# A change to a kernel

A Trainium2 kernel in raw Bass. Each change is traced through the code before it is run; then its result is given, and at the end why.

## The inputs

The reference program's inputs, by name, type and shape:

~~~text
L0_attn_hidden_states: float32 [8, 512, 128]
L0_attn_attention_mask: float32 [4, 128]
L0_attn_rel_embeddings: float32 [64, 128]
L0_attn_Wq: float32 [128, 128]
L0_attn_bq: float32 [128]
L0_attn_Wk: float32 [128, 128]
L0_attn_bk: float32 [128]
L0_attn_Wv: float32 [128, 128]
L0_attn_bv: float32 [128]
L0_attn_Wo: float32 [128, 128]
L0_attn_bo: float32 [128]
L0_attn_ln_scale: float32 [128]
L0_attn_ln_bias: float32 [128]
L0_ffn_weight: float32 [128, 128]
L1_attn_Wz_f: float32 [128, 128]
L1_attn_bz_f: float32 [128]
L1_attn_Wh_f: float32 [128, 128]
L1_attn_bh_f: float32 [128]
L1_attn_Wz_b: float32 [128, 128]
L1_attn_bz_b: float32 [128]
L1_attn_Wh_b: float32 [128, 128]
L1_attn_bh_b: float32 [128]
L1_attn_W_out: float32 [256, 128]
L1_attn_b_out: float32 [128]
L1_ffn_w_router: float32 [128, 8]
L1_ffn_wi: float32 [8, 128, 512]
L1_ffn_wo: float32 [8, 512, 128]
L2_attn_context: float32 [2, 256, 96]
L2_attn_Wq: float32 [128, 1024]
L2_attn_Wk: float32 [96, 1024]
L2_attn_Wv: float32 [96, 1024]
L2_attn_Wout: float32 [1024, 128]
L2_attn_bout: float32 [128]
L2_ffn_W_r: float32 [128, 128]
L2_ffn_W_k: float32 [128, 128]
L2_ffn_W_v: float32 [128, 128]
L2_ffn_mu_r: float32 [128]
L2_ffn_mu_k: float32 [128]
L3_attn_qkv_w: float32 [384, 128]
L3_attn_qkv_b: float32 [384]
L3_attn_kn_g: float32 [8]
L3_attn_kn_b: float32 [8]
L3_attn_vn_g: float32 [8]
L3_attn_vn_b: float32 [8]
L3_attn_temperature: float32 [16, 1, 1]
L3_attn_attn_bias: float32 [16, 8, 8]
L3_attn_p1_w: float32 [128, 128]
L3_attn_p1_b: float32 [128]
L3_attn_p2_w: float32 [128, 128]
L3_attn_p2_b: float32 [128]
L3_ffn_norm_g: float32 [128]
L3_ffn_norm_b: float32 [128]
L3_ffn_slot_g: float32 [128]
L3_ffn_slot_b: float32 [128]
L3_ffn_scale: float32 [1]
L3_ffn_slot_embeds: float32 [16, 64, 128]
L3_ffn_Wg: float32 [16, 128, 256]
L3_ffn_bg: float32 [16, 256]
L3_ffn_Wu: float32 [16, 128, 256]
L3_ffn_bu: float32 [16, 256]
L3_ffn_Wd: float32 [16, 256, 128]
L3_ffn_bd: float32 [16, 128]
~~~

## The kernel

This version passes the check below. Parts that the changes do not touch are left out, as marked.

~~~python
import numpy as np
from contextlib import ExitStack
import concourse.bass as bass
from concourse import mybir
F32 = mybir.dt.float32
F32R = mybir.dt.float32r
BF = mybir.dt.bfloat16
ACT = mybir.ActivationFunctionType
ALU = mybir.AluOpType
AX = mybir.AxisListType
NB, NT, NH = 8, 32, 16
SEQ = 512
NBH = NB * NH
SLOTS = 6
FRAME_D = (0, 576, 256, 832)
ROW_D = 4 * 128 + 64
ROW = ROW_D + FRAME_D[3] + 192
BACK_D = ROW_D - 64
BACK = BACK_D + FRAME_D[3] + 192
# ... lines 20 to 33 left out
def constants():
# ... lines 35 to 46 left out
    bc, bd = buckets(47, 48), buckets(17, 16)
# ... lines 48 to 59 left out
    c["rev"] = np.tile(np.arange(8, 0, -1).astype(np.float32)[None, :], (128, 1))
# ... lines 61 to 72 left out
    def wait_ge(self, sem, value):
        if value > self.seen.get(sem.name, 0):
            self.seen[sem.name] = value
            self.e.wait_ge(sem, value)
    def step(self, ins):
        self.n += 1
        ins.then_inc(self.own, 1)
    def settle(self):
        self.wait_ge(self.own, self.n)
class Arena:
    def __init__(self, nc, ar, at):
        self.nc, self.ar, self.at, self.top, self.n = nc, ar, at, 0, 0
# ... lines 85 to 90 left out
    def take(self, *dims, rows=128):
        n = int(np.prod(dims))
        ap = self.ar[0:rows, self.top:self.top + n]
        self.top += -(-n // 8) * 8
        assert self.top <= self.ar.shape[1], self.top
        return self.view(ap, dims)
# ... lines 97 to 105 left out
def bc(ap, shape):
    return ap.to_broadcast(shape)
# ... lines 108 to 113 left out
def mm(pe, out, lhsT, rhs, start, stop):
    return pe.e.matmul(out, lhsT, rhs, start=start, stop=stop)
# ... lines 116 to 119 left out
def act(ac, out, in_, func, bias=0.0, scale=1.0, accum=None):
    return ac.e.activation(out, in_, func, bias=bias, scale=scale, accum_out=accum)
def copy(ac, out, in_):
    return ac.e.activation(out, in_, ACT.Copy, bias=0.0, scale=1.0)
def ts(en, out, in0, s1, s2, op0, op1=None):
    if op1 is None:
        return en.e.tensor_scalar(out, in0, s1, None, op0)
    return en.e.tensor_scalar(out, in0, s1, s2, op0, op1)
def tt(en, out, in0, in1, op):
    return en.e.tensor_tensor(out, in0, in1, op)
def stt(dv, out, in0, s, in1, op0, op1):
    return dv.e.scalar_tensor_tensor(out, in0, s, in1, op0, op1)
def red(dv, out, in_, op):
    return dv.e.tensor_reduce(out, in_, AX.X, op)
def minus_max(dv, out, in_):
    return dv.e.tensor_reduce(out, in_, AX.X, ALU.max, negate=True)
def stats(dv, mv, st, src):
    n = src.shape[1]
    for i in range(n):
        dv.step(dv.e.bn_stats(st[:, i, :], src[:, i, :]))
# ... lines 140 to 142 left out
def newton(dv, y, v, tmp):
    dv.step(dv.e.reciprocal(y, tmp))
    dv.settle()
    dv.step(tt(dv, tmp, y, y, ALU.mult))
    dv.settle()
    dv.step(tt(dv, tmp, tmp, v, ALU.mult))
    dv.settle()
# ... lines 150 to 155 stand in the diff
        def sem(name):
            return ctx.enter_context(nc.semaphore(name))
        def sb(name, shape):
            return ctx.enter_context(nc.sbuf_tensor(name, shape, F32))
        X = sb("X", [128, NT, 128])
        xn_at = -(-nc.sbuf_base // 32) * 32
        XN = sb("XN", [128, NT, 128])
        xt_at = -(-nc.sbuf_base // 32) * 32
        XT = sb("XT", [128, NT * 128])
        ident192 = sb("ident", [128, 192])
        ident, halves_swapped = ident192[:, 0:128], ident192[:, 64:192]
        NMV, NY = sb("NMV", [128, NT, 2]), sb("NY", [128, NT])
        ar_at = -(-nc.sbuf_base // 32) * 32
        AR = sb("AR", [128, 40624])
        XNr = nc.alloc_sbuf_tensor_at("XNr", [128, NT, 128], F32R, offset=xn_at)
        XTr = nc.alloc_sbuf_tensor_at("XTr", [128, NT * 128], F32R, offset=xt_at)
        PS = ctx.enter_context(nc.psum_tensor("PS", [128, 8, 512], F32))
        scr = nc.dram_tensor("scr", [SLOTS, 128 * ROW], F32, kind="Internal").ap()
        qsc = nc.dram_tensor("qsc", [2 * QSZ], BF, kind="Internal").ap()
        pgd = nc.dram_tensor("pgd", [128, 3, 256], BF, kind="Internal").ap()
# ... lines 176 to 179 left out
        n_v, n_q, n_y, n_xd, n_xp, n_tr, n_xt = (sem("n_" + k) for k in ("v", "q", "y", "xd", "xp", "tr", "xt"))
        def norm_tiles(ar):
            return dict(st=ar.take(NT, 6), mv=ar.take(NT, 2), y=ar.take(NT), v=ar.take(NT), tmp=ar.take(NT))
        def norm_stats(dv, L, t, c, known):
            sl = slice(8 * c, 8 * c + 8)
# ... lines 185 to 188 left out
            ts(dv, t["v"][:, sl], mv[:, sl, 1], 1e-5, None, ALU.add).then_inc(n_v, 1)
        def norm_scale(dv, L, t, c, pool, known):
            sl = slice(8 * c, 8 * c + 8)
            mv = NMV if known else t["mv"]
            dv.wait_ge(n_v, 4 * L + c + 1)
            dv.wait_ge(n_q, 4 * L + c + 1)
            newton(dv, t["y"][:, sl], t["v"][:, sl], t["tmp"][:, sl]).then_inc(n_y, 1)
            dv.wait_ge(n_y, 4 * L + c + 1)
# ... lines 197 to 206 left out
        def norm_po(po, L, t, pool, known):
            mv = NMV if known else t["mv"]
            for c in range(4):
                po.wait_ge(n_y, 4 * L + c + 1)
# ... lines 211 to 213 left out
        def norm_root(ac, L, t, c):
            sl = slice(8 * c, 8 * c + 8)
# ... lines 216 to 220 left out
        def norm_xt1(ac, L, k, bank):
            ac.wait_ge(n_tr, 8 * L + k + 1)
            copy(ac, XT[:, k * 512:k * 512 + 512], PS[:, bank, :]).then_inc(n_xt, 1)
# ... lines 224 to 226 left out
        def norm_tr(pe, L, k, pooled, bank):
            pe.wait_ge(n_xd, 4 * L + k // 2 + 1)
# ... lines 229 to 238 left out
        A0 = Arena(nc, AR, ar_at)
        PTN = 6
        ptb = A0.take(PTN, 4, 512)
        wq, wk, wv, wo, sw = (A0.take(128) for _ in range(5))
        steps, window, bvt = A0.take(2, 128), A0.take(256), A0.take(128)
        colb, pat, mask16, far, gdif = A0.take(2), A0.take(3), A0.take(16), A0.take(2), A0.take(1)
# ... lines 245 to 253 left out
        XF = A0.take(3, 512)
        PARTS = [A0.take16(3, 512) for _ in range(3)]
# ... lines 256 to 266 left out
        PB = [A0.take(512) for _ in range(PBN)]
        TMP = A0.take(2, 4, 128)
        CT = A0.take(4, 4, 4, 8)
        RD = A0.take(4, 4)
        MX = A0.take(8)
        T1 = A0.take(4, 128)
        XR = A0.take(512)
# ... lines 274 to 286 stand in the diff
        pv_mm, os_c = sem("l0_pv"), sem("l0_os")
        m_mm, m_ac, m_dv, sp_a, sp_p = (sem("l0_" + k) for k in ("m_mm", "m_ac", "m_dv", "sp_a", "sp_p"))
        tn_v, tn_q, tn_n, t1_ok = (sem("l0_" + k) for k in ("tn_v", "tn_q", "tn_n", "t1"))
        qw = [sem(f"l0_qw{k}") for k in range(2)]
        opl = [sem(f"l0_opl{k}") for k in range(OPN)]
        opu = [sem(f"l0_opu{k}") for k in range(2)]
# ... lines 293 to 303 stand in the diff
            if 1 <= b < NB:
                uses += [(k, b - 1, 3 if k == "heads" else 0) for k in ("heads", "ct", "mo", "sw") if ENDS[k] == r]
            if 2 <= b < NB and r == ENDS["xt"]:
                uses.append(("xt", b - 2, 0))
            if b + 1 < NB:
                uses += [(k, b + 1, 0) for k, at in AHEAD.items() if r == at]
            if b < NB and r in HEADS:
                uses.append(("heads", b, HEADS.index(r)))
            return uses
        order = [(k, 0, 0) for k in ("q", "k", "far", "g0", "v")]
# ... lines 314 to 316 left out
        number, emptied, n_ac, n_dv = {}, [], 0, 0
        for i, use in enumerate(order):
# ... lines 319 to 329 left out
        def l0_pe(pe):
            pe.wait_ge(ld_id, 16)
            pe.wait_ge(ld_pos, 64)
            mm(pe, PS[0:64, 7, 0:128], relT, wk, True, True).then_inc(set_mm, 1)
            pe.wait_ge(set_dv, 1)
            mm(pe, PS[:, 6, 0:256], posk, oh[:, 0:256], True, True)
            mm(pe, PS[:, 6, 256:258], posk, oh[:, 256:258], True, True).then_inc(set_mm, 1)
# ... lines 337 to 341 left out
            def small_mm(use):
# ... lines 343 to 346 left out
                elif what == "far":
                    pe.wait_ge(*emptied[number["q", b, 0]])
                    pe.wait_ge(*emptied[number["k", b, 0]])
# ... lines 350 to 352 left out
                elif what == "g0":
                    pe.wait_ge(*emptied[number["k", b, 0]])
# ... lines 355 to 475 left out
        def l0_dv(dv):
# ... lines 477 to 510 left out
            def pattern(k):
# ... lines 512 to 514 left out
                if k < 2:
                    ts(dv, flat(OPU[k]), zero, pat[:, 2:3], None, ALU.add).then_inc(op_init, 1)
# ... lines 517 to 524 left out
            def v_out(b):
                dv.wait_ge(m_mm, number["v", b, 0] + 1)
                dv.wait_ge(po_init, VA_0)
                if b >= 2:
                    dv.wait_ge(pv_mm, 4 * (b - 1))
                tt(dv, VA[b % 2][:, :, :, 0:8], PS[:, B_M, :].rearrange("p (q h d) -> p q h d", q=4, h=16),
                   bc(bvt.rearrange("p (h d) -> p h d", h=16).unsqueeze(1), [128, 4, 16, 8]), ALU.add).then_inc(m_dv, 1)
# ... lines 532 to 552 left out
            def most(v):
# ... lines 554 to 557 left out
            def heads_out(b, g):
                ps = PS[:, B_M, :].rearrange("p (q h r) -> p q h r", q=4, h=4)
                dv.wait_ge(m_mm, number["heads", b, g] + 1)
# ... lines 561 to 563 left out
                if b and g == 0:
                    dv.wait_ge(m_mm, number["ct", b - 1, 0] + 1)
                tt(dv, CT[:, :, g, :, :], ps[:, :, :, 0:8], bc(RD.unsqueeze(3), [128, 4, 4, 8]), ALU.mult).then_inc(m_dv, 1)
            def tail(b, k):
                ps, xs = quarters(PS[:, B_M, :]), slice(b * 4, b * 4 + 4)
                if k == 0:
                    dv.wait_ge(m_mm, number["mo", b, 0] + 1)
# ... lines 571 to 578 stand in the diff
                    dv.settle()
                    if b:
                        dv.step(ts(dv, lv[:, 4:8], NMV[:, 4 * b - 4:4 * b, 1], 1e-5, None, ALU.add))
                    ts(dv, lv[:, 0:4], lmv[:, :, 1], 1e-7, None, ALU.add).then_inc(tn_v, 1)
                elif k == 2:
# ... lines 584 to 598 stand in the diff
                                     ALU.subtract, ALU.mult)
                        ins.then_inc(tn_n, 1)
                else:
                    dv.wait_ge(t1_ok, b + 1)
                    stats(dv, NMV[:, xs, :], nst4, X[:, xs, :])
# ... lines 604 to 607 left out
            for u in range(STEPS0 + 1):
# ... lines 609 to 614 left out
                if 0 <= u - 1 < 4 * NBH:
                    most(u - 1)
                if 1 <= b < NB:
                    if r == ENDS["heads"] + 1:
# ... lines 619 to 634 stand in the diff
            copy(ac, PGS[:, 0], PGF).then_inc(set_ac, 1)
            ac.wait_ge(set_dv, 5)
# ... lines 637 to 639 left out
            def xf_out(what, b):
                ps, k = PS[:, B_M, :], ("q", "k", "far", "g0").index(what)
                ac.wait_ge(m_mm, number[what, b, 0] + 1)
# ... lines 643 to 652 left out
            def split_ac(b, k, half):
                n = 64 if k == 2 else 128
                P, x, tmp = PARTS[k][0:n], XF[0:n, k, :], XR[0:n]
                if half == 0:
                    ac.wait_ge(*emptied[number[("q", "k", "far")[k], b, 0]])
# ... lines 658 to 660 left out
                else:
                    ac.wait_ge(sp_p, 6 * b + 2 * k + 1)
                    copy(ac, P[:, 1], tmp).then_inc(sp_a, 1)
# ... lines 664 to 668 left out
            def p_out(v):
                n, ib = divmod(v, 4)
                ac.wait_ge(t_mm, v + 1)
                if n >= PTN:
                    ac.wait_ge(pv_mm, (n - PTN) // 4 + 1)
                copy(ac, ptb[:, n % PTN, :, ib * 128:ib * 128 + 128], quarters(PS[:, 3 + v % 2, :])).then_inc(to_a, 1)
            def os_out(G):
                ac.wait_ge(pv_mm, G + 1)
                if G:
                    ac.wait_ge(m_mm, number["heads", (G - 1) // 4, (G - 1) % 4] + 1)
                copy(ac, OS, PS[:, B_PV, :]).then_inc(os_c, 1)
            def ct_out(b):
# ... lines 681 to 690 stand in the diff
            xf_out("q", 0)
            xf_out("k", 0)
            split_ac(0, 0, 0)
            norm_root(ac, 0, NT0, 1)
            xf_out("far", 0)
            split_ac(0, 0, 1)
            xf_out("g0", 0)
# ... lines 698 to 710 left out
            act(ac, sw, sw, ACT.Sign).then_inc(sgn, 1)
            for u in range(STEPS0 + 1):
# ... lines 713 to 725 left out
                if k == 0 and 0 <= G < 4 * NB:
                    os_out(G)
# ... lines 728 to 742 stand in the diff
                po.wait_ge(sp_a, 6 * b + 2 * k + 1 + half)
                po.wait_ge(sp_p, 6 * b + 2 * k + half)
                if half == 0:
                    if b >= 4:
                        po.wait_ge(m_mm, number["xt", b - 4, 0] + 1)
                    tt(po, tmp, x, P[:, 0], ALU.subtract).then_inc(sp_p, 1)
                else:
                    tt(po, P[:, 2], tmp, P[:, 1], ALU.subtract).then_inc(sp_p, 1)
            def corr(n, x):
                b, h = divmod(n, 16)
                step = G0A[b % 2][:, x, :, h:h + 1]
                po.wait_ge(*emptied[number["g0", b, 0]])
                if n >= 1:
                    po.wait_ge(g_o, 2 * (n - 1) + x + 1)
                tt(po, TMP[:, x], bc(steps[:, x].unsqueeze(1), [128, 4, 128]), bc(step, [128, 4, 128]), ALU.mult).then_inc(p_cr, 1)
            def own_band(n):
# ... lines 759 to 763 left out
                tt(po, W[:, 192:960].rearrange("p (f c) -> p f c", f=3), strided(C[:, 64:192], (128, 3), (1, 256)),
                   bc(window.unsqueeze(1), [128, 3, 256]), ALU.mult).then_inc(p_w, 1)
            def tail(b):
                xs = slice(b * 4, b * 4 + 4)
                po.wait_ge(tn_n, max(1, 2 * b))
                po.wait_ge(ld[0], 13 * 16)
                po.step(tt(po, T1, T1, bc(lnsc.unsqueeze(1), [128, 4, 128]), ALU.mult))
                po.settle()
                po.step(tt(po, T1, T1, bc(lnb.unsqueeze(1), [128, 4, 128]), ALU.add))
# ... lines 773 to 778 stand in the diff
                ts(po, XN[:, i, :], X[:, i, :], NT0["mv"][:, i, 0:1], NT0["y"][:, i:i + 1], ALU.subtract, ALU.mult).then_inc(n_xp, 1)
            norm7(0)
            for k in range(3):
                split(0, k, 0)
                norm7(k + 1)
# ... lines 784 to 790 left out
            for u in range(STEPS0 + 1):
# ... lines 792 to 797 left out
                if ib == 2 and n + 5 < NBH:
                    corr(n + 5, 0)
# ... lines 800 to 808 stand in the diff
            sp.e.dma_start(pgd, PGS).then_inc(pg_w, 16)
            sp.wait_ge(pg_w, 16)
            sp.wait_ge(po_init, PGO_0)
            for k, parts in enumerate(((0, 1, 2, 0, 1, 0), (0, 0, 0, 1, 1, 2))):
                for x, part in enumerate(parts):
                    src = bass.AP(pgd.tensor, part * 256 + k * 128, [[768, 8], [8 * 768, 16], [1, 128]])
                    sp.e.dma_start(PGO[8 * x:8 * x + 8, k], src).then_inc(pg_r, 16)
# ... lines 816 to 858 left out
            def read(n):
# ... lines 860 to 864 left out
                src = bass.AP(scr.tensor, n % SLOTS * 128 * ROW + 64, [[ROW - 1, 128], [1, BACK]])
                sp.e.dma_start(CD[n % 3], src).then_inc(rd[n % 3], 16)
# ... lines 867 to 877 left out
            for dst, name in ((lnsc, "l0_lnsc"), (lnb, "l0_lnb"), (bot, "l0_bot")):
                sp.e.dma_start(dst, a[name]).then_inc(ld[0], 16)
# ... lines 880 to 892 left out
        def after_l0(en):
            en.wait_ge(s_mm, 4 * NBH)
            en.wait_ge(m_mm, len(order))
            en.wait_ge(os_c, 4 * NB)
            en.wait_ge(m_ac, n_ac)
            en.wait_ge(m_dv, n_dv)
            en.wait_ge(tn_q, NB)
# ... lines 900 to 902 left out
            en.wait_ge(to_a, 4 * NBH)
            en.wait_ge(s_ex, 4 * NBH)
# ... lines 905 to 923 stand in the diff
        EO1 = A1.take(4, 8, 128)
        HT = [A1.take(4, 512) for _ in range(2)]
        HT += [quarters(AR[0:128, zg_at:zg_at + 2048])]
        DD = [A1.take(8, 64) for _ in range(5)]
        DR = [A1.rounded(f"DR{k}", 8, 64) for k in range(3)]
        xl1_at = A1.top
        XL1 = A1.rounded("XL1", NT, 128)
        XH1 = XTr[:, :].rearrange("p (a b) -> p a b", b=128)
        CTB = [quarters(t) for t in (*A_, Z_[0])]
        on_po, cx_dv, u_mm, a_ac, g_dv, gz_po, sc_dv, bo_po, so_mm, so_dv = (
            sem("l1_" + k) for k in ("ones", "c1x", "u_mm", "sig", "g_dv", "gz_po", "scan", "bout", "so_mm", "so_dv"))
        rt_mm, rt_dv = (sem("l1_rt_" + k) for k in ("mm", "dv"))
        xh_ac, xl_po, d_dv, di_mm, xin_ac = (sem("l1_" + k) for k in ("xh", "xl", "d", "di_mm", "xin"))
        up_mm, ge_ac, dn_mm, eo_dv = (sem("l1_" + k) for k in ("up_mm", "gelu", "dn_mm", "eo"))
        cd_dv, cd_po, ct_mm, cc_ac, cm_mm, cx1_dv = (sem("l1_" + k) for k in ("cd_dv", "cd_po", "ct_mm", "cc", "cm_mm", "cx"))
# ... lines 939 to 949 stand in the diff
            after_l0(sp)
            for dst, name in ((wi, "wi"), (wo2, "wo2")):
                sp.e.dma_start(dst, a[name]).then_inc(ld[1], 16)
            sp.wait_ge(di_mm, NT)
            for dst, name in ((wkT, "l2_wkT"), (wqT, "l2_wqT"), (wvT, "l2_wvT"), (wout2, "l2_wout"), (ctxT, "ctxT")):
                sp.e.dma_start(dst, a[name]).then_inc(ld_w2, 16)
        def l1_pe(pe, small_mm):
# ... lines 957 to 959 left out
            def tokens(b):
                pe.wait_ge(*(emptied[number["xt", b, 0]] if b < LAST else (m_ac, n_ac + 1)))
            def unit(u):
# ... lines 963 to 967 left out
                mm(pe, PS[:, 2 * u % 4, :], w1[2 * d], xb, True, True).then_inc(u_mm, 1)
                if u >= 2:
                    pe.wait_ge(g_dv, u - 1)
                mm(pe, PS[:, (2 * u + 1) % 4, :], w1[2 * d + 1], xb, True, True).then_inc(u_mm, 1)
            def scan_out(b):
# ... lines 973 to 976 left out
                for q in range(4):
                    sl = slice(q * 128, q * 128 + 128)
# ... lines 979 to 981 left out
            def trail():
                v1, v2 = (E.rearrange("p (b q) e -> p b q e", q=4) for E in (E1, E2))
                pe.wait_ge(rt_dv, 2)
                pe.wait_ge(on_po, 1)
                for k, v in enumerate((v1, v2)):
                    ov = PS[:, 7, 256 * k:256 * k + 256].rearrange("p (b q e) -> p b q e", q=4, e=8)
                    for q in range(4):
                        prev = [(v, j) for j in range(q)] + ([(v1, j) for j in range(4)] if k else [])
                        ins = mm(pe, ov[:, :, q, :], trile, v[:, :, q, :], True, not prev)
                        for x, (pv_, j) in enumerate(prev):
                            ins = mm(pe, ov[:, :, q, :], ones128, pv_[:, :, j, :], False, x == len(prev) - 1)
                ins.then_inc(rt_mm, 1)
            for u in range(16):
                unit(u)
                for what, b, g in (("heads", LAST, 3), ("ct", LAST, 0), ("mo", LAST, 0), ("sw", LAST, 0), ("xt", LAST - 1, 0)):
                    if u == END0[what]:
                        small_mm((what, b, g))
                if u in ROUTER:
# ... lines 1000 to 1006 stand in the diff
                if u == END0["tr7"]:
                    pe.wait_ge(xn_dv, NB)
                    pe.wait_ge(*emptied[number["xt", LAST - 1, 0]])
                    for q in range(4):
                        ins = tr(pe, PS[:, 7, q * 128:q * 128 + 128], XN[:, 4 * LAST + q, :])
                    ins.then_inc(m_mm, 1)
# ... lines 1013 to 1018 left out
            for g in range(8):
# ... lines 1020 to 1022 left out
                for q in range(4):
# ... lines 1024 to 1029 left out
                    mm(pe, ps, XL1[:, i, :], Df, False, q == 3).then_inc(di_mm, 1)
# ... lines 1031 to 1042 left out
            pe.wait_ge(rt_dv, 3)
# ... lines 1044 to 1073 left out
                        ins = tr(pe, PS[:, i % 2, c * 128:c * 128 + 128], Df[:, c * 128:c * 128 + 128])
                    ins.then_inc(ct_mm, 1)
# ... lines 1076 to 1122 stand in the diff
                dv.wait_ge(u_mm, 2 * u + 2)
                dv.wait_ge(a_ac, 3 * u + 3)
                stt(dv, G, PS[:, (2 * u + 1) % 4, :], c1x[:, 2 * d + 1:2 * d + 2], G, ALU.add, ALU.max).then_inc(g_dv, 1)
            def scan(u):
                rv = slice(None, None, -1) if u % 2 else slice(None)
                H = H_[u % 4]
# ... lines 1129 to 1132 left out
                dv.e.tensor_tensor_scan(H if not u % 2 else H[:, :], A_[u % 3][:, rv], G_[u % 3][:, rv], 0.0,
                                        ALU.mult, ALU.add).then_inc(sc_dv, 1)
            def scan_out(b):
                xs = slice(b * 4, b * 4 + 4)
                dv.wait_ge(so_mm, b + 1)
                dv.wait_ge(bo_po, b + 1)
                tt(dv, X[:, xs, :], X[:, xs, :], quarters(PS[:, 4 + b % 2, :]), ALU.add).then_inc(so_dv, 1)
            def normed(b):
                dv.settle()
# ... lines 1142 to 1178 stand in the diff
            for i in range(NT):
                if i >= 3:
                    dv.wait_ge(di_mm, i - 2)
                tt(dv, DR[i % 3], bc(iota.unsqueeze(1), [128, 8, 64]), bc(PRI[:, i, :].unsqueeze(2), [128, 8, 64]),
                   ALU.is_equal).then_inc(d_dv, 1)
            dv.wait_ge(a_ac, 49)
            dv.step(red(dv, s8, PROB, ALU.add))
# ... lines 1186 to 1188 left out
            tt(dv, PROB, PROB, col(s8), ALU.mult).then_inc(rt_dv, 1)
# ... lines 1190 to 1194 left out
            dv.wait_ge(rt_dv, 4)
            for u in range(NT + 5):
                i = u - 5
                if 0 <= i < NT:
                    dv.wait_ge(cm_mm, i + 1)
                    tt(dv, X[:, i, :], X[:, i, :], PS[:, 4 + i % 4, 0:128], ALU.add).then_inc(cx1_dv, 1)
                i = u
                if i < NT:
                    if i >= 5:
                        dv.wait_ge(ct_mm, i - 4)
# ... lines 1205 to 1211 stand in the diff
                d = u % 2
                p0, p1 = PS[:, 2 * u % 4, :], PS[:, (2 * u + 1) % 4, :]
# ... lines 1214 to 1217 left out
                act(ac, A_[u % 3], p0, ACT.Sigmoid, bias=c1x[:, 2 * d:2 * d + 1], scale=-1.0).then_inc(a_ac, 1)
                act(ac, Z_[u % 3], p0, ACT.Sigmoid, bias=c1[:, 2 * d:2 * d + 1]).then_inc(a_ac, 1)
                ac.wait_ge(u_mm, 2 * u + 2)
# ... lines 1221 to 1241 stand in the diff
                    copy(ac, XH1[:, i, :], XN[:, i, :]).then_inc(xh_ac, 1)
                if g:
# ... lines 1244 to 1255 left out
            for i in range(NT):
                ac.wait_ge(ct_mm, i + 1)
# ... lines 1258 to 1273 stand in the diff
                    tt(po, xb, xb, bc(bout.unsqueeze(1), [128, 4, 128]), ALU.add).then_inc(bo_po, 1)
            after_l0(po)
            for i in range(NT):
                po.wait_ge(xh_ac, i + 1)
                tt(po, XL1[:, i, :], XN[:, i, :], XH1[:, i, :].bitcast(F32), ALU.subtract).then_inc(xl_po, 1)
            po.wait_ge(rt_dv, 4)
            for i in range(NT):
                if i >= 5:
                    po.wait_ge(ct_mm, i - 4)
                for e in (1, 5):
                    ins = ts(po, DD[i % 5][:, e, :], iota, PRI[:, i, e:e + 1], PROB[:, i, e:e + 1], ALU.is_equal, ALU.mult)
                ins.then_inc(cd_po, 1)
# ... lines 1286 to 1292 left out
        MH = [A2.rounded(f"MH{k}", 8, 512) for k in range(2)]
        VW = [A2.rounded(f"VW{k}", 4, 8, 128) for k in range(2)]
# ... lines 1295 to 1297 left out
        A2.top = xl1_at
# ... lines 1299 to 1301 left out
        A2.top = base2
        GU = [A2.take(1024, rows=96) for _ in range(2)]
        NT2 = norm_tiles(A2)
        A2.top = base2
# ... lines 1306 to 1327 left out
        for use in order2:
# ... lines 1329 to 1338 left out
        def l2_pe(pe):
# ... lines 1340 to 1361 left out
            def scores(v):
                bh, q = divmod(v, 4)
                b, h = divmod(bh, 8)
                sl = slice((4 * b + q) * 128, (4 * b + q) * 128 + 128)
# ... lines 1366 to 1390 left out
            def misc(what, b):
# ... lines 1392 to 1399 left out
                for q in range(4):
                    sl = slice(q * 128, q * 128 + 128)
# ... lines 1402 to 1420 left out
        def l2_dv(dv):
# ... lines 1422 to 1432 left out
            for b in range(NB):
                sl = slice(b * 512, b * 512 + 512)
# ... lines 1435 to 1448 left out
            def o_out(b):
                xs = slice(b * 4, b * 4 + 4)
# ... lines 1451 to 1459 left out
            def lo(v):
                bh, q = divmod(v, 4)
                sl = slice(q * 128, q * 128 + 128)
# ... lines 1463 to 1471 left out
            def norm(v):
# ... lines 1473 to 1499 left out
        def l2_ac(ac):
# ... lines 1501 to 1505 left out
            for k in range(16):
                h = k // 2
                j, g = divmod(h, 2)
                dst = MH[0][:, h, :] if k % 2 == 0 else VW[0][:, j, 4 * g:4 * g + 4, :].rearrange("p h c -> p (h c)")
# ... lines 1510 to 1512 left out
            for b in range(NB):
                sl = slice(b * 512, b * 512 + 512)
# ... lines 1515 to 1552 left out
        def l2_po(po):
# ... lines 1554 to 1556 left out
            def norm(v):
# ... lines 1558 to 1560 left out
            for u in range(NV2 + 6):
# ... lines 1562 to 1569 left out
                for b in range(NB):
                    xs = slice(b * 4, b * 4 + 4)
# ... lines 1572 to 1601 left out
        A3.top = save3
# ... lines 1603 to 1614 left out
        A3.top = base3
        eo_at = A3.top
        EO = A3.take(8, NB, 128)
        A3.top = eo_at
# ... lines 1619 to 1626 left out
        A3.top = base3
# ... lines 1628 to 1632 left out
        A3.top = slt_at
# ... lines 1634 to 1668 left out
        def l3_pe(pe):
# ... lines 1670 to 1672 left out
            def front(what, b):
                n = cnt_pe[what, b] - 1
                ps = PS[:, f_bank[what, b], :]
                sl = slice(b * SEQ, b * SEQ + SEQ)
# ... lines 1677 to 1708 left out
            def scores(v):
                b, p = divmod(v, 8)
                sl, sp_ = slice(b * SEQ, b * SEQ + SEQ), slice(p * 128, p * 128 + 128)
# ... lines 1712 to 1752 left out
        def l3_dv(dv):
# ... lines 1754 to 1760 left out
            def front(what, b):
                k = b % 2
                xs, src = slice(b * 4, b * 4 + 4), XN[:, 4 * b:4 * b + 4, :]
# ... lines 1764 to 1818 left out
                elif what == "lo":
                    sl = slice(b * SEQ, b * SEQ + SEQ)
# ... lines 1821 to 1840 left out
                else:
                    x = int(what == "slo1")
                    sl = slice(x * 512, x * 512 + 512)
# ... lines 1844 to 1852 left out
            def lo(v):
                g, q = divmod(v, 4)
                sl = slice(q * 128, q * 128 + 128)
# ... lines 1856 to 1864 left out
            def norm(v):
# ... lines 1866 to 1880 left out
        def l3_ac(ac):
# ... lines 1882 to 1886 left out
            def front(what, b):
                sl = slice(b * SEQ, b * SEQ + SEQ)
# ... lines 1889 to 1948 left out
        def l3_po(po):
# ... lines 1950 to 1954 left out
            def front(what, b):
                xs, src = slice(b * 4, b * 4 + 4), XN[:, 4 * b:4 * b + 4, :]
# ... lines 1957 to 2094 left out
        def co_pe(pe):
            def scores(v):
                i, x = divmod(v, 2)
                sl, sx = slice(i * 128, i * 128 + 128), slice(x * 512, x * 512 + 512)
# ... lines 2099 to 2228 left out
        def run_ac(g):
            ac = Engine(g, own["ac"])
            for dst, name in ((wk, "l0_wk"), (bkt, "l0_bkt")):
                ac.e.dma_start(dst, a[name]).then_inc(ld_pos, 16)
            ac.e.dma_start(X[:, :, :], a["x"]).then_inc(ld_x, 16)
            ac.e.dma_start(wo, a["l0_wo"]).then_inc(ld[0], 16)
            l1_ac(ac, *l0_ac(ac))
# ... lines 2236 to 2240 left out
            ex_ac(ac)
            after_experts(ac)
# ... lines 2243 to 2249 stand in the diff
            l3_po(po)
            after_slots(po)
            ex_po(po)
        def run_sp(g):
            sp = Engine(g, own["sp"])
            sp.e.dma_start(ident192[:, :], a["ident"]).then_inc(ld_id, 16)
            for dst, name in ((relT, "relT"), (oh, "oh")):
                sp.e.dma_start(dst, a[name]).then_inc(ld_pos, 16)
            for dst, name in ((wq, "l0_wq"), (colb, "l0_cols"), (mask16, "mask16"), (pat, "pat"), (wv, "l0_wv"), (bvt, "l0_bvt"),
                              (steps, "steps"), (window, "window"), (sw, "l0_sw")):
                sp.e.dma_start(dst, a[name]).then_inc(ld[0], 16)
# ... lines 2261 to 2269 left out
            sp.e.dma_start(out, X[:, :, :]).then_inc(o_st, 16)
# ... lines 2271 to 2339 left out
~~~

## The check

Each version is built for the chip and then run in the instruction-level simulator with its race detector on. The run must end, and the outputs must be finite and agree with the reference within bounds. A version can fail by a data race, a semaphore race, a deadlock, NaN or inf, wrong values, a read of memory that it has not written, or a refusal by the build. The simulator fills memory that was never written with NaN and refuses most reads of bytes that still belong to an earlier tile.

## Change 1, to the kernel above

~~~diff
--- before.py
+++ after.py
@@ -150,6 +150,12 @@
     dv.step(ts(dv, tmp, tmp, -0.5, 1.5, ALU.mult, ALU.add))
     dv.settle()
     return tt(dv, y, y, tmp, ALU.mult)
+def newton3(dv, y, v, tmp):
+    dv.step(stt(dv, y, tmp, -0.5, tmp, ALU.mult, ALU.mult))
+    dv.settle()
+    dv.step(tt(dv, y, y, v, ALU.mult))
+    dv.settle()
+    return stt(dv, y, y, 1.5, tmp, ALU.add, ALU.mult)
 def program(nc, a, out):
     ctx = ExitStack()
     with ctx:
@@ -274,13 +280,14 @@
         CTT = flat(T1)
         nst4 = A0.take(4, 6)
         lst, lmv, ly, lv, ltmp = A0.take(4, 6), A0.take(4, 2), A0.take(8), A0.take(8), A0.take(8)
+        minus_half = A0.take(8)
         NT0 = dict(st=flat(PB[0].rearrange("p (a b) -> p a b", b=1))[:, 0:192].rearrange("p (a b) -> p a b", b=6),
                    mv=PB[1][:, 0:64].rearrange("p (a b) -> p a b", b=2),
                    y=PB[2][:, 0:32], v=PB[2][:, 64:96], tmp=PB[2][:, 128:160])
         B_PV, B_G, B_M = 5, 6, 7
         dv_init, po_init, op_init = sem("dv_init"), sem("po_init"), sem("op_init")
         PT_0, GG_0 = 1, 4
-        PGO_0, VA_0 = 1, 3
+        PGO_0, VA_0, HALF_0 = 1, 3, 4
         sgn, set_mm, set_dv, set_ac, sel_ok, pg_w, pg_r = (sem("set_" + k) for k in ("sgn", "mm", "dv", "ac", "sel", "pgw", "pgr"))
         s_mm, s_ad, s_mx, s_ex, t_mm, to_a = (sem("l0_" + k) for k in ("s_mm", "s_ad", "s_mx", "s_ex", "t_mm", "to_a"))
         g_mm, g_o, p_cr, p_w = (sem("l0_" + k) for k in ("g_mm", "g_o", "p_cr", "p_w"))
@@ -293,11 +300,12 @@
         wr = [sem(f"l0_wr{k}") for k in range(2)]
         rd = [sem(f"l0_rd{k}") for k in range(3)]
         STEPS0 = 4 * NBH + 14
-        AHEAD = {"q": 1, "k": 3, "far": 13, "g0": 15, "v": 35}
+        AHEAD = {"q": 1, "k": 3, "far": 13, "g0": 15, "v": 51}
         XF_OUT = {2: "q", 4: "k", 14: "far", 16: "g0"}
         SPLIT_AT = 5
         HEADS = (33, 47, 62)
-        ENDS = {"heads": 17, "ct": 19, "mo": 29, "sw": 31, "root": 34, "norm": 36, "sum": 38, "xt": 45, "last": 48}
+        ENDS = {"heads": 17, "ct": 19, "mo": 29, "stats": 32, "root": 34, "norm": 41, "tokens": 44, "sw": 45, "sum": 47, "xt": 49,
+                "last": 57}
         def small(u):
             b, r = divmod(u, 64)
             uses = []
@@ -571,8 +579,6 @@
                     dv.wait_ge(ld[0], 13 * 16)
                     tt(dv, T1, ps, bc(bot.unsqueeze(1), [128, 4, 128]), ALU.add).then_inc(m_dv, 1)
                 elif k == 1:
-                    dv.wait_ge(m_mm, number["sw", b, 0] + 1)
-                    tt(dv, X[:, xs, :], ps, X[:, xs, :], ALU.add).then_inc(m_dv, 1)
                     dv.wait_ge(*emptied[number["mo", b, 0]])
                     dv.settle()
                     stats(dv, lmv, lst, T1)
@@ -584,15 +590,20 @@
                     dv.wait_ge(tn_v, b + 1)
                     dv.wait_ge(tn_q, b + 1)
                     w = 8 if b else 4
-                    dv.step(newton(dv, ly[:, 0:w], lv[:, 0:w], ltmp[:, 0:w]))
+                    dv.step(newton3(dv, ly[:, 0:w], lv[:, 0:w], ltmp[:, 0:w]))
                     dv.settle()
                     for q in range(4):
                         ins = ts(dv, T1[:, q, :], T1[:, q, :], lmv[:, q, 0:1], ly[:, q:q + 1], ALU.subtract, ALU.mult)
                     ins.then_inc(tn_n, 1)
+                elif k == 3:
+                    dv.wait_ge(m_mm, number["sw", b, 0] + 1)
+                    tt(dv, X[:, xs, :], ps, X[:, xs, :], ALU.add).then_inc(m_dv, 1)
+                elif k == 5:
                     if b:
                         done = 6 * min(b + 3, NB)
                         dv.wait_ge(sp_p, done)
                         dv.wait_ge(sp_a, done)
+                        dv.settle()
                         dv.step(dv.e.tensor_copy(NY[:, 4 * b - 4:4 * b], ly[:, 4:8]))
                         for i in range(4 * b - 4, 4 * b):
                             ins = ts(dv, XR[:, i % 4 * 128:i % 4 * 128 + 128], X[:, i, :], NMV[:, i, 0:1], ly[:, 4 + i % 4:5 + i % 4],
@@ -619,16 +630,20 @@
                         heads_out(b - 1, 3)
                     if r == ENDS["mo"] + 1:
                         tail(b - 1, 0)
-                    if r == ENDS["sw"] + 1:
+                    if r == ENDS["stats"]:
                         tail(b - 1, 1)
                     if r == ENDS["norm"]:
                         tail(b - 1, 2)
+                    if r == ENDS["tokens"]:
+                        tail(b - 1, 5)
+                    if r == ENDS["sw"] + 1:
+                        tail(b - 1, 3)
                 if b + 1 < NB and r == AHEAD["v"] + 1:
                     v_out(b + 1)
                 if b < NB and r - 1 in HEADS:
                     heads_out(b, HEADS.index(r - 1))
                 if 1 <= b < NB and r == ENDS["last"]:
-                    tail(b - 1, 3)
+                    tail(b - 1, 4)
             return heads_out, tail
         def l0_ac(ac):
             ac.wait_ge(set_dv, 4)
@@ -681,10 +696,6 @@
                 ac.wait_ge(m_mm, number["ct", b, 0] + 1)
                 ac.wait_ge(t1_ok, b)
                 copy(ac, CTT, PS[:, B_M, :]).then_inc(m_ac, 1)
-            def root(b):
-                w = 8 if b else 4
-                ac.wait_ge(tn_v, b + 1)
-                act(ac, ltmp[:, 0:w], lv[:, 0:w], ACT.Sqrt).then_inc(tn_q, 1)
             def xt_out(b):
                 ac.wait_ge(m_mm, number["xt", b, 0] + 1)
                 copy(ac, XT[:, b * SEQ:b * SEQ + SEQ], PS[:, B_M, :]).then_inc(m_ac, 1)
@@ -728,15 +739,14 @@
                 if 1 <= b < NB:
                     if r == ENDS["ct"] + 1:
                         ct_out(b - 1)
-                    if r == ENDS["root"]:
-                        root(b - 1)
                     if b >= 2 and r == ENDS["xt"] + 1:
                         xt_out(b - 2)
-            return ct_out, root, xt_out
+            return ct_out, xt_out
         def l0_po(po):
             po.e.memset(PGO, 0.0).then_inc(po_init, 1)
             for k in range(2):
                 po.e.memset(VA[k], 1.0).then_inc(po_init, 1)
+            po.e.memset(minus_half, -0.5).then_inc(po_init, 1)
             def split(b, k, half):
                 n = 64 if k == 2 else 128
                 P, x, tmp = PARTS[k][0:n], XF[0:n, k, :], XR[0:n]
@@ -773,6 +783,11 @@
                 po.settle()
                 po.wait_ge(*emptied[number["sw", b, 0]])
                 tt(po, X[:, xs, :], X[:, xs, :], T1, ALU.add).then_inc(t1_ok, 1)
+            def root(b):
+                w = 8 if b else 4
+                po.wait_ge(po_init, HALF_0)
+                po.wait_ge(tn_v, b + 1)
+                tt(po, ltmp[:, 0:w], lv[:, 0:w], minus_half[:, 0:w], ALU.pow).then_inc(tn_q, 1)
             def norm7(c):
                 po.wait_ge(n_y, c + 1)
                 i = 8 * c + 7
@@ -800,9 +815,11 @@
                 k, late = divmod(r - SPLIT_AT - 2, 3)
                 if b + 1 < NB and 0 <= k < 6 and late == 0:
                     split(b + 1, k // 2, k % 2)
+                if 1 <= b < NB and r == ENDS["root"]:
+                    root(b - 1)
                 if 1 <= b < NB and r == ENDS["sum"]:
                     tail(b - 1)
-            return tail
+            return root, tail
         def l0_sp(sp):
             sp.wait_ge(set_dv, 6)
             sp.wait_ge(set_ac, 2)
@@ -905,19 +922,20 @@
             en.wait_ge(pv_mm, 4 * NB)
         A1 = Arena(nc, AR, ar_at)
         names1 = ["wz_f", "wh_f", "wz_b", "wh_b"]
+        H_, A_ = [A1.take(512) for _ in range(4)], [A1.take(512) for _ in range(3)]
+        PRI, PROB = A1.take(NT, 8), A1.take(NT, 8)
+        assert 2 * 2048 <= A1.top
         w1 = [A1.take(128) for _ in names1]
         c1, c1x = A1.take(4), A1.take(4)
         wout, bout = A1.take(2, 128), A1.take(128)
         router, trile, iota, rev = A1.take(8), A1.take(128), A1.take(64), A1.take(8)
-        ones128 = A1.take(128)
-        PRI, PROB = A1.take(NT, 8), A1.take(NT, 8)
-        v7, tmp7 = A1.take(4), A1.take(4)
+        assert A1.top <= 4 * 2048 and 4 * NB % 2 == 0 and PTN == 6
+        ones128, v7, tmp7 = A1.take(128), A1.take(4), A1.take(4)
         L, L2, E1, E2, W_ = (A1.take(NT, 8) for _ in range(5))
         m8, s8 = A1.take(NT), A1.take(NT)
-        A_, (Z0, *ZG) = [A1.take(512) for _ in range(3)], [A1.take(512) for _ in range(6)]
+        Z0, *ZG = [A1.take(512) for _ in range(6)]
         Z_, G_ = [Z0, *ZG[:2]], ZG[2:]
         zg_at = A1.top - 5 * 512
-        H_ = [A1.take(512) for _ in range(4)]
         assert A1.top <= PTN * 2048
         wi, wo2 = A1.take(8, 512), A1.take(8, 4, 128)
         XIN = A1.take(8, 8, 64)
@@ -939,11 +957,11 @@
         xn_dv = sem("l1_xn")
         NL1 = 11 * 16
         LAST = NB - 1
-        END0 = {"heads": 0, "ct": 1, "mo": 2, "sw": 3, "root": 4, "norm": 5, "sum": 6, "xt": 6, "last": 7, "root7": 8, "norm7": 9,
-                "tr7": 10}
-        ROUTER = {1: (0, 4), 2: (4, 8), 3: (8, 12), 4: (12, 16), 5: (16, 20), 7: (20, 24), 9: (24, 28), 12: (28, 32)}
+        END0 = {"heads": 0, "ct": 1, "mo": 2, "stats": 3, "sw": 4, "root": 4, "norm": 5, "sum": 6, "xt": 8, "last": 8, "root7": 9,
+                "norm7": 10, "tr7": 11}
+        ROUTER = {5: (0, 4), 6: (4, 8), 7: (8, 12), 8: (12, 16), 9: (16, 20), 10: (20, 24), 11: (24, 28), 13: (28, 32)}
         def l1_sp(sp):
-            sp.wait_ge(pv_mm, 4 * NB)
+            sp.wait_ge(pv_mm, 4 * NB - 1)
             for dst, name in [*zip(w1, names1), (c1, "l1_cols"), (wout, "l1_wout"), (bout, "l1_bout"), (router, "router"),
                               (trile, "trile"), (iota, "iota"), (rev, "rev")]:
                 sp.e.dma_start(dst, a[name]).then_inc(ld[1], 16)
@@ -1000,7 +1018,7 @@
                     tokens((ROUTER[u][1] - 1) // 4)
                     for i in range(*ROUTER[u]):
                         ins = mm(pe, PS[:, 6, i * 8:i * 8 + 8], XT[:, i * 128:i * 128 + 128], router, True, True)
-                    if ROUTER[u][1] == NT:
+                    if ROUTER[u][1] >= NT - 4:
                         ins.then_inc(rt_mm, 1)
                 if u % 2 and u >= 3:
                     scan_out(u // 2 - 1)
@@ -1076,47 +1094,50 @@
         def l1_dv(dv, heads_out, tail):
             full = [128, NT, 8]
             col = lambda v: bc(v.unsqueeze(2), full)
-            revb = bc(rev.unsqueeze(1), full)
             dv.wait_ge(ld[1], NL1)
             dv.wait_ge(pv_mm, 4 * NB)
             for k in range(4):
                 ts(dv, c1x[:, k:k + 1], c1[:, k:k + 1], 1.0 if k % 2 else -1.0, 0.5 if k % 2 else 0.0, ALU.mult, ALU.add).then_inc(cx_dv, 1)
-            def first_max(dst, src):
+            def first_max(dst, src, sl):
+                w, m = W_[:, sl], m8[:, sl]
+                most = bc(m.unsqueeze(2), list(w.shape))
                 dv.settle()
-                dv.step(red(dv, m8, src, ALU.max))
+                dv.step(red(dv, m, src, ALU.max))
                 dv.settle()
-                dv.step(tt(dv, W_, src, col(m8), ALU.is_equal))
+                dv.step(tt(dv, w, src, most, ALU.is_equal))
                 dv.settle()
-                dv.step(tt(dv, W_, W_, revb, ALU.mult))
+                dv.step(tt(dv, w, w, bc(rev.unsqueeze(1), list(w.shape)), ALU.mult))
                 dv.settle()
-                dv.step(red(dv, m8, W_, ALU.max))
+                dv.step(red(dv, m, w, ALU.max))
                 dv.settle()
-                return tt(dv, dst, W_, col(m8), ALU.is_equal)
-            def route(k):
+                return tt(dv, dst, w, most, ALU.is_equal)
+            def route(k, sl):
+                l, m = L[:, sl], m8[:, sl]
                 if k == 0:
-                    dv.wait_ge(rt_mm, 1)
-                    dv.step(dv.e.tensor_copy(L.rearrange("p a b -> p (a b)"), PS[:, 6, 0:256]))
+                    dv.wait_ge(rt_mm, 1 if sl.start == 0 else 2)
                     dv.settle()
-                    dv.step(red(dv, m8, L, ALU.max))
+                    dv.step(dv.e.tensor_copy(l.rearrange("p a b -> p (a b)"), PS[:, 6, 8 * sl.start:8 * sl.stop]))
                     dv.settle()
-                    tt(dv, PROB, L, col(m8), ALU.subtract).then_inc(rt_dv, 1)
-                elif k == 3:
-                    dv.wait_ge(rt_dv, 1)
-                    dv.step(first_max(E1, L))
-                elif k == 4:
+                    dv.step(red(dv, m, l, ALU.max))
                     dv.settle()
-                    dv.step(stt(dv, L2, E1, -3.0e38, L, ALU.mult, ALU.add))
-                    first_max(E2, L2).then_inc(rt_dv, 1)
-                elif k == 8:
-                    dv.wait_ge(rt_mm, 2)
-                    dv.wait_ge(rt_dv, 2)
-                    ps = PS[:, 7, :].rearrange("p (k n e) -> p k n e", k=2, e=8)
-                    dv.step(tt(dv, E1, E1, ps[:, 0], ALU.mult))
-                    dv.step(tt(dv, E2, E2, ps[:, 1], ALU.mult))
+                    dv.step(tt(dv, PROB[:, sl], l, bc(m.unsqueeze(2), list(l.shape)), ALU.subtract))
+                elif k == 1:
+                    dv.step(first_max(E1[:, sl], l, sl))
+                else:
                     dv.settle()
-                    dv.step(tt(dv, PRI, E1, E2, ALU.max))
-                    dv.settle()
-                    ts(dv, PRI, PRI, -1.0, None, ALU.add).then_inc(rt_dv, 1)
+                    dv.step(stt(dv, L2[:, sl], E1[:, sl], -3.0e38, l, ALU.mult, ALU.add))
+                    first_max(E2[:, sl], L2[:, sl], sl).then_inc(rt_dv, 1)
+            def counted():
+                dv.wait_ge(rt_mm, 3)
+                dv.wait_ge(rt_dv, 2)
+                dv.settle()
+                ps = PS[:, 7, :].rearrange("p (k n e) -> p k n e", k=2, e=8)
+                dv.step(tt(dv, E1, E1, ps[:, 0], ALU.mult))
+                dv.step(tt(dv, E2, E2, ps[:, 1], ALU.mult))
+                dv.settle()
+                dv.step(tt(dv, PRI, E1, E2, ALU.max))
+                dv.settle()
+                ts(dv, PRI, PRI, -1.0, None, ALU.add).then_inc(rt_dv, 1)
             def gate(u):
                 d, G = u % 2, G_[u % 3]
                 dv.wait_ge(cx_dv, 4)
@@ -1142,37 +1163,40 @@
                 for i in range(4 * b, 4 * b + 4):
                     ins = ts(dv, XN[:, i, :], X[:, i, :], NMV[:, i, 0:1], NY[:, i:i + 1], ALU.subtract, ALU.mult)
                 ins.then_inc(xn_dv, 1)
-            ROUTE = {13: (0,), 14: (3,), 15: (4,)}
+            first, last = slice(0, NT - 4), slice(NT - 4, NT)
+            ROUTE = {12: ((0, first),), 13: ((1, first),), 14: ((2, first),), 15: ((0, last), (1, last), (2, last))}
             for u in range(16):
                 gate(u)
                 if u:
                     scan(u - 1)
                 if u % 2 and u >= 3:
                     scan_out(u // 2 - 1)
-                for k in ROUTE.get(u, ()):
-                    route(k)
+                for k, sl in ROUTE.get(u, ()):
+                    route(k, sl)
                 if u < LAST:
                     normed(u)
                 if u == END0["heads"]:
                     heads_out(LAST, 3)
                 if u == END0["mo"]:
                     tail(LAST, 0)
-                if u == END0["sw"]:
+                if u == END0["stats"]:
                     tail(LAST, 1)
                 if u == END0["norm"]:
                     tail(LAST, 2)
+                    tail(LAST, 3)
+                    tail(LAST, 5)
                 if u == END0["last"]:
-                    tail(LAST, 3)
+                    tail(LAST, 4)
                     dv.settle()
                     ts(dv, v7, NMV[:, 4 * LAST:NT, 1], 1e-5, None, ALU.add).then_inc(tn_v, 1)
                 if u == END0["norm7"]:
                     dv.wait_ge(tn_v, NB + 1)
                     dv.wait_ge(tn_q, NB + 1)
-                    dv.step(newton(dv, NY[:, 4 * LAST:NT], v7, tmp7))
+                    dv.step(newton3(dv, NY[:, 4 * LAST:NT], v7, tmp7))
                     dv.settle()
                     normed(LAST)
             scan(15)
-            route(8)
+            counted()
             scan_out(7)
             after_l0(dv)
             dv.wait_ge(rt_dv, 3)
@@ -1205,7 +1229,7 @@
                     for e in (0, 2, 3, 4, 6, 7):
                         ins = ts(dv, DD[i % 5][:, e, :], iota, PRI[:, i, e:e + 1], PROB[:, i, e:e + 1], ALU.is_equal, ALU.mult)
                     ins.then_inc(cd_dv, 1)
-        def l1_ac(ac, ct_out, root, xt_out):
+        def l1_ac(ac, ct_out, xt_out):
             ac.wait_ge(ld[1], NL1)
             ac.wait_ge(cx_dv, 4)
             for u in range(16):
@@ -1221,21 +1245,16 @@
                 act(ac, G_[u % 3], p1, ACT.Sigmoid, bias=c1[:, 2 * d + 1:2 * d + 2]).then_inc(a_ac, 1)
                 if u == END0["ct"]:
                     ct_out(LAST)
-                if u == END0["root"]:
-                    root(LAST)
                 if u == END0["xt"]:
                     xt_out(LAST - 1)
-                if u == END0["root7"]:
-                    ac.wait_ge(tn_v, NB + 1)
-                    act(ac, tmp7, v7, ACT.Sqrt).then_inc(tn_q, 1)
                 if u == END0["tr7"]:
                     ac.wait_ge(m_mm, len(order) + 1)
                     copy(ac, XT[:, LAST * SEQ:NB * SEQ], PS[:, 7, :]).then_inc(m_ac, 1)
             after_l0(ac)
-            ac.wait_ge(rt_dv, 1)
+            ac.wait_ge(rt_dv, 2)
             act(ac, PROB, PROB, ACT.Exp).then_inc(a_ac, 1)
             ac.wait_ge(u_mm, 32)
-            ac.wait_ge(rt_mm, 1)
+            ac.wait_ge(rt_mm, 2)
             ac.wait_ge(xn_dv, NB)
             for g in range(8):
                 for i in range(4 * g, 4 * g + 4):
@@ -1258,16 +1277,22 @@
                 if i >= 4:
                     ac.wait_ge(cm_mm, i - 3)
                 copy(ac, CTB[i % 4], quarters(PS[:, i % 2, :])).then_inc(cc_ac, 1)
-        def l1_po(po, tail):
+        def l1_po(po, root, tail):
             po.wait_ge(pv_mm, 4 * NB)
             po.e.memset(ones128, 1.0).then_inc(on_po, 1)
             po.wait_ge(ld[1], NL1)
+            half7 = minus_half[:, 0:4]
             for u in range(16):
                 po.wait_ge(g_dv, u + 1)
                 po.wait_ge(a_ac, 3 * u + 3)
                 tt(po, G_[u % 3], G_[u % 3], Z_[u % 3], ALU.mult).then_inc(gz_po, 1)
+                if u == END0["root"]:
+                    root(LAST)
                 if u == END0["sum"]:
                     tail(LAST)
+                if u == END0["root7"]:
+                    po.wait_ge(tn_v, NB + 1)
+                    tt(po, tmp7, v7, half7, ALU.pow).then_inc(tn_q, 1)
                 if u % 2:
                     xb = X[:, u // 2 * 4:u // 2 * 4 + 4, :]
                     po.wait_ge(xn_dv, u // 2 + 1)
@@ -2243,7 +2268,7 @@
             co_ac(ac)
         def run_po(g):
             po = Engine(g, own["po"])
-            l1_po(po, l0_po(po))
+            l1_po(po, *l0_po(po))
             after_l1(po)
             l2_po(po)
             after_l2(po)
~~~

### Trace

1. Hunks in order.
- `newton3`: three DVE ops on y, v, tmp.
- `minus_half = A0.take(8)`, `HALF_0 = 4`.
- `AHEAD["v"]` becomes 51. In `ENDS`, stats is 32, norm 41, tokens 44, sw 45, sum 47, xt 49 and last 57.
- The DVE `tail` is split into k = 0, 1, 2, 3, 5 and else. Its X add moves from k=1 to k=3.
- `root` moves from ACT Sqrt to Pool `pow`, and a fourth Pool memset is added.
- The A1 order puts H_, A_, PRI and PROB first, and `l1_sp` waits `4 * NB - 1`.
- `END0` and `ROUTER` move, and `rt_mm` gets one more increment.
- Routing is cut into tiles 0:28 and 28:32, with `counted` at the end.
- `l1_ac` loses `root`, `l1_po` gains it, and the call becomes `*l0_po(po)`.

2. Arithmetic. Pool writes tmp = v^-0.5. `newton3` forms y = -0.5·tmp², then y·v, then (y+1.5)·tmp. That is one Newton step for the reciprocal root, with a settle between dependent ops. tmp is never overwritten. The sign and constants are right.

3. `pow` on Pool. Both inputs and the output are fp32 in SBUF, so no PSUM operand appears. The Trainium skill does not say whether Pool takes `pow`; this stays a small open risk.

4. Who writes `minus_half`? `po.e.memset(minus_half, -0.5).then_inc(po_init, 1)` is the fourth increment (PGO 1, VA 2 and 3, half 4). `root` waits `po_init, HALF_0`, which is 4. `VA_0` = 3 still names the second VA memset.

5. Can layer 1 overwrite `minus_half` before `root7` at u=9? `after_l0` waits only `tn_q, NB`, so SP may load wi and wo2 before `root7`. A1 below wi sums thus: H_ 2048, A_ 1536, PRI and PROB 512, giving 4096. w1 512, c1 and c1x 16, wout 256, bout 128, and router to rev 208 give 5216. ones128, v7 and tmp7 give 5360, L to W_ 6640, m8 and s8 6704, and Z0 with ZG 9776. wi and wo2 therefore span 9776 to 17968. A0 before `minus_half` holds at least ptb 12288, small tensors to 13616, XF 1536, PARTS about 2304, TMP 1024, CT 512, T1 512, XR 512 and three PB (NT0 names PB[2]), which is above 21000. The SP loads do not reach it. DVE writes its later tiles after its own `tn_q, NB + 1` wait, ACT after `xn_dv, NB`, and Pool after its own read, with `xh_ac` in between. This suspicion closes.

6. The early SP load. Slots of ptb are 2048 words. `pv_mm` ≥ 31 means groups 0 to 30, heads n ≤ 123, are read. The last heads 124, 125, 126, 127 use slots 4, 5, 0, 1. The eleven loads write 4096 to 5216, all in slot 2, whose last head is 122. `p_out` for slot 2 precedes that read through `to_a`. c1x and ones128 lie there too, but their writers wait `pv_mm, 4 * NB`. H_, A_, PRI and PROB lie in slots 0 and 1, and their writers follow `cx_dv` or `pv_mm` 32. NL1 = 11·16 matches eleven loads.

7. `zg_at` is taken directly after ZG, so it names the ZG start as before, and the A1 total is unchanged. What A2 lays over the moved H_ and A_ stands partly in lines left out.

8. Order of bank 7. In a middle block PE does q1, k3, far13, g0 15, heads17, ct19, mo29, heads33, sw45, heads47, xt49, v51, heads62. DVE empties at 18, 30, 34, 46, 48, 52, 63 and ACT at 2, 4, 14, 16, 20, 50. Both follow the same sequence. What `sw` reads stands in lines left out.

9. Tail chain. stats at 32 gives `tn_v`, Pool root at 34 gives `tn_q`, k=2 runs at 41 and k=5 at 44. Count of `tn_n`: b=0 gives 1, b=1 gives 2 then 3, so Pool's `max(1, 2 * b)` is the k=2 increment. Pool adds T1 to X at 47 after `emptied[number["sw", b, 0]]`, met at DVE 46. k=4 at 57 waits `t1_ok, b + 1`. For XR, k=5 waits six splits per batch up to b+3, done by r=22, and PE's xt is at 49. Nothing crosses.

10. Layer-1 start, for a deadlock. DVE stats at u=3, Pool root at u=4 (needs `g_dv` 5), DVE k=2, 3, 5 at u=5 (needs PE sw at u=4), Pool sum at 6, DVE last at 8, Pool root7 at 9, DVE norm7 at 10, PE tr7 at 11, ACT copy at 11. `scan(4)` needs `gz_po` 5, issued before `root(LAST)`. `normed(6)` at u=6 follows the NY write at u=5. Every wait looks backward.

11. Router counts. `ROUTER[11]` ends at 28 and gives `rt_mm` 1; `ROUTER[13]` gives 2; `trail` gives 3. Waits are 1, 2, 3 on DVE and 2 on ACT. `rt_dv` is 1 and 2 after the halves, 3 after `counted`, 4 after the PROB scaling; `trail` waits 2. XT batch 6 is copied at ACT u=8 and batch 7 at u=11, both before their `tokens`.

12. Does DVE read bank 6 while PE writes it? At DVE u=12 the copy reads `PS[:, 6, 0:224]` after `rt_mm` 1. At PE u=13 router matmuls write columns 224 to 256 of bank 6. Before them PE waits `g_dv` 12 and `tokens(7)`, neither of which covers the DVE copy, which follows gate(12). Printed waits leave these two unordered. The bytes are disjoint, but the Trainium skill states that disjoint columns of one bank and quadrant still collide if simultaneous. By timing, PE needs only gate(11), while DVE must still do scan(10), scan_out, gate(12) and scan(11) first. The four small matmuls thus tend to finish earlier. The hazard is real as a missing order but not as an expected overlap.

13. Slices in `first_max`: w, m, dst are cut alike, `most` is built from the sliced m, and every op pair has a settle. `counted` waits `rt_dv, 2` for E2. The values equal the undivided routing, since all reductions run per tile.

14. Weighing. No certain fault was found. The riskiest access is the bank 6 read of step 12: byte-disjoint, separated by schedule, but closed by no wait, so a bank-level race is the first alternative. `pow` on Pool is second. The forecast is a narrow pass, resting on the disjoint columns and on the wait `rt_mm` 1 covering the columns actually read.

Verdict before the run: it passes the check (chance of passing: 57 in 100).

### Result

The version failed with a data race.

~~~text
PsumBankConflict: PSUM bank conflict (core 0): DVE READ(PS) and the earlier PE WRITE(PS) both use PSUM bank 6, partitions 0-31, and nothing orders them: the earlier instruction is PE instruction #6183 and engine DVE is only synchronized with PE instructions through #6177.
Prior Instruction I-7943 :  PE Matmult out=[dt.float32@PS_set+3320:[[4096, 128], [1, 8]]] in=[dt.float32@AR_set+5008:[[40624, 128], [1, 8]], dt.float32@XT_set+3968:[[4096, 128], [1, 128]]] start_tensor_calc=True stop_tensor_calc=True tile_size=(128, 128) tile_position=(0, 0)  update:S[l1_rt_mm]++1
Current Instruction I-19721 : DVE TensorCopy wait:S[l1_rt_mm]>=1 out=[dt.float32@AR_set+5360:[[40624, 128], [1, 224]]] in=[dt.float32@PS_set+3072:[[4096, 128], [1, 224]]]  update:S[own_dv]++1
~~~

## Trying a fix

Step 12 found this. PS+3320 is column 248 of bank 6, the tile-31 matmul (#6183); DVE I-19721 reads columns 0 to 224 from PS+3072. `rt_mm` 1 and `gate(12)` reach only #6177. Bank 7 is already freed by `tokens(7)`, so the last four tiles go there.

~~~diff
--- before.py
+++ after.py
@@ -1018,5 +1018,5 @@
                     tokens((ROUTER[u][1] - 1) // 4)
                     for i in range(*ROUTER[u]):
-                        ins = mm(pe, PS[:, 6, i * 8:i * 8 + 8], XT[:, i * 128:i * 128 + 128], router, True, True)
+                        ins = mm(pe, PS[:, 6 + i // (NT - 4), i * 8:i * 8 + 8], XT[:, i * 128:i * 128 + 128], router, True, True)
                     if ROUTER[u][1] >= NT - 4:
                         ins.then_inc(rt_mm, 1)
@@ -1117,5 +1117,5 @@
                     dv.wait_ge(rt_mm, 1 if sl.start == 0 else 2)
                     dv.settle()
-                    dv.step(dv.e.tensor_copy(l.rearrange("p a b -> p (a b)"), PS[:, 6, 8 * sl.start:8 * sl.stop]))
+                    dv.step(dv.e.tensor_copy(l.rearrange("p a b -> p (a b)"), PS[:, 6 + sl.start // (NT - 4), 8 * sl.start:8 * sl.stop]))
                     dv.settle()
                     dv.step(red(dv, m, l, ALU.max))
~~~

Tiles 0 to 27 stay in bank 6 and tiles 28 to 31 use bank 7. `tokens(7)` waits for the ACT copy out of bank 7, and `trail` waits `rt_dv` 2, which follows the second DVE copy. No semaphore count or space changes, and no wait is added that could deadlock. The remaining risk is a second fault hidden by the first, above all in the moved A1 tiles or left-out lines. Chance of passing: 83 in 100.

The patched version passed the check.

The run confirms that with tiles 28 to 31 in bank 7 the check finds no conflict and the values hold; the patched version was not run on a chip. The patch cures the fault: the two accesses no longer share a bank, and `tokens(7)` and `rt_dv` 2 order bank 7's other uses. It adds no wait and gives up no part of the change, only 32 columns of bank 7 until `trail`. No other printed place needs mending.

## Why change 1 failed

The deciding rule stands in the message and in the Trainium skill's PSUM page: accesses to one bank and quadrant by two engines need an order even at disjoint columns. Before the change, `if ROUTER[u][1] == NT:` gave the only increment ahead of the copy, so `rt_mm` 1 covered all router writes. An actual overlap on trn2 raises `PSUM_COLLISION` and can corrupt the read. No wait excludes it, so a chip is exposed; that was not run.

The trace in hindsight. Step 12 found the exact pair and cited the bank rule, then set it aside: "The hazard is real as a missing order but not as an expected overlap." It assumed that likely timing separates two unordered accesses. The check's race detector asks for an order, and step 12 had already shown that `g_dv` 12 and `tokens(7)` give none.

Step 14 then rested the pass "on the disjoint columns and on the wait `rt_mm` 1 covering the columns actually read". Step 12 had itself noted that disjoint columns still collide. The four later matmuls lie outside that wait.

Step 3's doubt about `pow` on Pool was unfounded for this check: the patched version keeps that operation and passes. No chip run shows it.

To carry over. When a read of a PSUM bank is split so that its first part starts before the bank's last matmul, look for a wait, direct or through other engines, that orders that read against the later writes to the same bank and quadrant. Disjoint columns and a favourable schedule do not replace that order. Putting the later writes in another bank, as the patch does, removes the need for it, provided that the other bank's own uses are ordered.
